# A change to a kernel

A Trainium2 kernel in raw Bass. Each change is traced through the code before it is run; then its result is given, and at the end why.

## The inputs

From the reference program:

~~~python
kernel_name = 'mk_metaformer_d4_conv_nchw256_r4_b13ede'
~~~

The reference program's inputs, by name, type and shape:

~~~text
x: float32 [4, 64, 16, 16]
L0_conv_fc_w: float32 [64, 64]
L0_conv_fc_b: float32 [64]
L0_conv_dist_w: float32 [16, 64]
L0_conv_bn_gamma: float32 [64]
L0_conv_bn_beta: float32 [64]
L0_ffn_router_w: float32 [8, 64]
L0_ffn_w1: float32 [8, 682, 64]
L0_ffn_w2: float32 [8, 64, 682]
L0_ffn_w3: float32 [8, 682, 64]
L1_conv_Wq: float32 [64, 64]
L1_conv_Wk: float32 [16, 64]
L1_conv_Wv: float32 [16, 64]
L1_conv_gamma_q: float32 [64]
L1_conv_beta_q: float32 [64]
L1_conv_gamma_v: float32 [16]
L1_conv_beta_v: float32 [16]
L1_conv_pos_w: float32 [16, 1, 7, 7]
L1_conv_pos_b: float32 [16]
L1_ffn_Wr: float32 [64, 8]
L1_ffn_br: float32 [8]
L1_ffn_W1: float32 [8, 64, 128]
L1_ffn_b1: float32 [8, 128]
L1_ffn_W2: float32 [8, 128, 64]
L1_ffn_b2: float32 [8, 64]
L1_ffn_gamma: float32 [64]
L1_ffn_beta: float32 [64]
L2_conv_w_qkv: float32 [384, 64, 3, 3]
L2_conv_head_scale: float32 [8]
L2_conv_w_out: float32 [64, 128, 1, 1]
L2_conv_gamma: float32 [64]
L2_conv_beta: float32 [64]
L2_ffn_gate_w: float32 [64, 8]
L2_ffn_gate_b: float32 [8]
L2_ffn_w1: float32 [8, 64, 256]
L2_ffn_b1: float32 [8, 256]
L2_ffn_w2: float32 [8, 256, 64]
L2_ffn_b2: float32 [8, 64]
L3_conv_w_l: float32 [32, 64, 3, 3]
L3_conv_s_l: float32 [32]
L3_conv_o_l: float32 [32]
L3_conv_w_r: float32 [32, 64, 3, 3]
L3_conv_s_r: float32 [32]
L3_conv_o_r: float32 [32]
L3_conv_w_t: float32 [32, 64, 3, 3]
L3_conv_s_t: float32 [32]
L3_conv_o_t: float32 [32]
L3_conv_w_b: float32 [32, 64, 3, 3]
L3_conv_s_b: float32 [32]
L3_conv_o_b: float32 [32]
L3_conv_w2: float32 [64, 32, 3, 3]
L3_conv_s2: float32 [64]
L3_conv_o2: float32 [64]
L3_conv_w1: float32 [64, 64, 1, 1]
L3_conv_s1: float32 [64]
L3_conv_o1: float32 [64]
L3_ffn_W_gat: float32 [64, 16]
L3_ffn_att_src: float32 [4, 4]
L3_ffn_att_dst: float32 [4, 4]
L3_ffn_b_gat: float32 [16]
L3_ffn_ln_gamma: float32 [16]
L3_ffn_ln_beta: float32 [16]
L3_ffn_W1: float32 [4, 64, 128]
L3_ffn_b1: float32 [4, 128]
L3_ffn_W2: float32 [4, 128, 64]
L3_ffn_b2: float32 [4, 64]
L3_ffn_edge_index: int32 [2, 262144]
~~~

## The kernel

This version passes the check below. Parts that the changes do not touch are left out, as marked.

~~~python
from contextlib import ExitStack
import numpy as np
import concourse.bass as bass
from concourse import mybir
F32 = mybir.dt.float32
F32R = mybir.dt.float32r
F16 = mybir.dt.float16
I32 = mybir.dt.int32
ALU = mybir.AluOpType
ACT = mybir.ActivationFunctionType
AX = mybir.AxisListType
P = 128
C = 64
B, HH, WW = 4, 16, 16
N = HH * WW
T = B * N
NB = T // P
HALF = 512
# ... lines 19 to 21 left out
        self.sem, self.n, self.base = sem, 0, 0
# ... lines 23 to 31 left out
class Shared:
    def __init__(self, nc, ctx):
        self.nc, self.ctx, self.sems, self.norms, self.backs, self.pads = nc, ctx, {}, 0, 0, 0
        self.dve_step = Chain(self.sem("dve_step"))
        self.act_step = Chain(self.sem("act_step"))
        sb = lambda name, shape: ctx.enter_context(nc.sbuf_tensor(name, shape, F32))
        self.X = sb("X", [P, NB, C])
# ... lines 39 to 43 left out
        self.Y = sb("Y", [C, T])
        self.Y2 = sb("Y2", [P, HALF])
        self.ident = sb("ident", [P, P])
        self.PS = ctx.enter_context(nc.psum_tensor("PS", [P, 8, HALF], F32))
    def sem(self, name):
        if name not in self.sems:
            self.sems[name] = self.nc.alloc_semaphore(name)
        return self.sems[name]
    def retire(self):
        kept = ("dve_step", "act_step", "norm_", "y_", "padded_zero", "early_")
        done = [n for n in self.sems if not n.startswith(kept)]
# ... lines 55 to 60 left out
    do = lambda ins: m.dve_step(v, ins)
# ... lines 62 to 75 left out
def norm_scalar(a, m, padded=None):
    k = m.norms + 1
    a.wait_ge(m.sem("norm_var"), k)
    a.activation(m.stat[:, 2, :], m.stat[:, 1, :], ACT.Sqrt).then_inc(m.sem("norm_dev"), 1)
    for h in range(2):
        a.wait_ge(m.sem("norm_turned"), 2 * (k - 1) + h + 1)
        a.copy(m.XT[0:C, h * HALF:(h + 1) * HALF], m.PS[0:C, h, :]).then_inc(m.sem("norm_xt"), 1)
    if padded is not None:
        a.wait_ge(m.sem("padded_zero"), m.pads + 1)
        for low in range(2):
            for b in range(B):
                src = m.PS[0:C, b // 2, (b % 2) * N:(b % 2 + 1) * N].rearrange("c (h w) -> c h w", h=HH)
                a.copy(padded[low * C:(low + 1) * C, b, 1 - low:1 - low + HH, 1:1 + WW], src).then_inc(m.sem("norm_pad"), 1)
def norm_tensor(t, m):
    k = m.norms + 1
    t.wait_ge(m.sem("norm_out"), k)
    for j in range(NB):
        last = t.transpose(m.PS[0:C, j // 4, (j % 4) * P:(j % 4 + 1) * P], m.Xn[:, j, :], m.ident[:])
        if j % 4 == 3:
            last.then_inc(m.sem("norm_turned"), 1)
    t.wait_ge(m.sem("norm_xt"), 2 * k)
def back_tensor(t, m, stacked=False):
    t.wait_ge(m.sem("y_ready"), m.backs + 1)
    if stacked:
        for j in range(NB // 2):
            last = t.transpose(m.PS[:, 7, j * P:(j + 1) * P], m.Y2[:, j * P:(j + 1) * P], m.ident[:])
    else:
        for j in range(NB):
            last = t.transpose(m.PS[:, 7, j * C:(j + 1) * C], m.Y[:, j * P:(j + 1) * P], m.ident[0:C, 0:C])
    last.then_inc(m.sem("y_turned"), 1)
# ... lines 106 to 114 left out
def batch_stats_vector(v, m, rows, src, stats, agg, eps, gamma, beta, scale, shift, tag):
    do = lambda ins: m.dve_step(v, ins)
    for j, s in enumerate(src):
        do(v.bn_stats(stats[0:rows, j, :], s))
    do(v.bn_aggr(agg[0:rows, 0:2], stats[0:rows, 0:len(src), :]))
    v.tensor_scalar(agg[0:rows, 2:3], agg[0:rows, 1:2], eps, None, ALU.add).then_inc(m.sem(tag + "_var"), 1)
    v.wait_ge(m.sem(tag + "_dev"), 1)
    do(v.reciprocal(agg[0:rows, 4:5], agg[0:rows, 3:4]))
    do(v.tensor_tensor(scale, gamma, agg[0:rows, 4:5], ALU.mult))
    do(v.tensor_tensor(agg[0:rows, 5:6], agg[0:rows, 0:1], scale, ALU.mult))
    v.tensor_tensor(shift, beta, agg[0:rows, 5:6], ALU.subtract).then_inc(m.sem(tag + "_affine"), 1)
    v.wait_ge(m.sem(tag + "_affine"), 1)
def batch_stats_scalar(a, m, rows, agg, tag):
    a.wait_ge(m.sem(tag + "_var"), 1)
    a.activation(agg[0:rows, 3:4], agg[0:rows, 2:3], ACT.Sqrt).then_inc(m.sem(tag + "_dev"), 1)
def softmax_vector(v, m, p, rows, blocks, mx, tag, k):
    do = lambda ins: m.dve_step(v, ins)
    shape = [rows, blocks, 8]
# ... lines 133 to 143 left out
    do = lambda ins: m.dve_step(v, ins)
# ... lines 145 to 149 left out
        do(v.match_replace(out=marked[:, b, 0:wide + 8 - keep], in_to_replace=top8[:, b, :],
                           in_values=p16[:, b, 0:wide + 8 - keep], imm_value=-2 * BIG))
# ... lines 152 to 156 left out
        block = ctx.enter_context(nc.Block())
        @block.sync
        def _(sp):
            sp.dma_start(m.ident[:], w["ident"]).then_inc(loaded, 16)
            sp.dma_start(xc[:].rearrange("c (b n) -> c b n", b=B), w["x"]).then_inc(loaded, 16)
            sp.dma_start(m.XT[C:C + 1, :], w["ones"]).then_inc(loaded, 16)
            sp.wait_ge(loaded, 48)
        @block.tensor
        def _(t):
            t.wait_ge(loaded, 48)
            for j in range(NB):
                last = t.transpose(m.PS[:, 0, j * C:(j + 1) * C], xc[:, j * P:(j + 1) * P], m.ident[0:C, 0:C])
            last.then_inc(m.sem("x_turned"), 1)
        @block.vector
        def _(v):
            v.wait_ge(m.sem("x_turned"), 1)
            m.dve_step(v, v.tensor_copy(m.X[:], m.PS[:, 0, :].rearrange("p (n c) -> p n c", n=NB)))
# ... lines 174 to 176 left out
        block = ctx.enter_context(nc.Block())
        @block.tensor
        def _(t):
            for j in range(NB):
                last = t.transpose(m.PS[0:C, j // 4, (j % 4) * P:(j % 4 + 1) * P], m.X[:, j, :], m.ident[:])
            last.then_inc(m.sem("out_turned"), 1)
        @block.vector
        def _(v):
            v.wait_ge(m.sem("out_turned"), 1)
            v.tensor_copy(xc[:].rearrange("c (k f) -> c k f", k=2), m.PS[0:C, 0:2, :]).then_inc(m.sem("out_ready"), 1)
        @block.sync
        def _(sp):
            sp.wait_ge(m.sem("out_ready"), 1)
            sp.dma_start(out, xc[:].rearrange("c (b n) -> c b n", b=B)).then_inc(m.sem("stored"), 16)
            sp.wait_ge(m.sem("stored"), 16)
EMB, NEAR = 16, 24
# ... lines 193 to 197 left out
        sb = lambda name, shape: ctx.enter_context(nc.sbuf_tensor("l0c_" + name, shape, F32))
        dist_w, fc_w, bn = sb("dist_w", [C, EMB]), sb("fc_w", [C + 1, C]), sb("bn", [C, 2])
# ... lines 200 to 208 left out
        stats, agg, aff = sb("stats", [C, 2, 6]), sb("agg", [C, 8]), sb("aff", [C, 2])
        sig, lo = sb("sig", [C, T]), sb("lo", [C, T])
        S = lambda name: m.sem("l0c_" + name)
        ew.whole(nc, ctx)
        block = ctx.enter_context(nc.Block())
        @block.sync
        def _(sp):
            sp.dma_start(dist_w[:], w["l0_dist_w"]).then_inc(S("w"), 16)
            sp.dma_start(fc_w[:], w["l0_fc_w"]).then_inc(S("w"), 16)
            sp.dma_start(bn[:], w["l0_bn"]).then_inc(S("w"), 16)
            sp.wait_ge(S("w"), 48)
            ew.load(sp, w)
        @block.gpsimd
        def _(g):
            ew.ready(g)
            for k, buf in enumerate((left, right)):
                if k:
                    g.wait_ge(S("minus"), 2 * k)
                g.memset(buf[:], 0.0).then_inc(S("minus"), 1)
                g.wait_ge(S("minus"), 2 * k + 1)
                at = 64 if buf is left else 32
                g.memset(buf[at:at + EMB, :], -1.0).then_inc(S("minus"), 1)
            g.wait_ge(S("minus"), 4)
            ew.split(g)
# ... lines 233 to 377 left out
            v.tensor_tensor(m.Y[:], lo[:], sig[:], ALU.mult).then_inc(m.sem("y_ready"), 1)
# ... lines 379 to 382 left out
HP = -(-HID // -(-HID // P))
# ... lines 384 to 388 left out
        sb = lambda name, shape, dt=F32: ctx.enter_context(nc.sbuf_tensor("l0w_" + name, shape, dt))
# ... lines 390 to 395 left out
        sb = lambda name, shape: ctx.enter_context(nc.sbuf_tensor("l0w_" + name, shape, F32))
        self.raw = [sb(f"raw{s}", [2 * C, 2, HID]) for s in range(RAWS)]
        self.w2 = sb("w2", [P, E0, len(HT), C])
    def sem(self, name):
        return self.m.sem("early_" + name)
    def load(self, sp, w):
        S, full, tail = self.sem, HT[:-1], HT[-1]
# ... lines 403 to 419 left out
        S = self.sem
# ... lines 421 to 431 left out
def l0_ffn_stage(nc, m, w, ew):
    with ExitStack() as ctx:
        sb = lambda name, shape, dt=F32: ctx.enter_context(nc.sbuf_tensor("l0f_" + name, shape, dt))
# ... lines 435 to 443 left out
        S = lambda name: m.sem("l0f_" + name)
        NJ = len(HT)
        steps = [(e, h, j) for e in range(E0) for h in range(2) for j in range(NJ)]
# ... lines 447 to 459 left out
        block = ctx.enter_context(nc.Block())
# ... lines 461 to 533 left out
            t.wait_ge(m.sem("y_ready"), m.backs + 1)
# ... lines 535 to 539 left out
        def _(a):
# ... lines 541 to 546 left out
            def high(q):
# ... lines 548 to 652 left out
def l1_conv_stage(nc, m, w):
    with ExitStack() as ctx:
        sb = lambda name, shape, dt=F32: ctx.enter_context(nc.sbuf_tensor("l1c_" + name, shape, dt))
# ... lines 656 to 669 left out
        stats = sb("stats", [P, 7, 2, 6])
        agg6, aff6, agg7, aff7 = sb("agg6", [P, 6, 8]), sb("aff6", [P, 6, 2]), sb("agg7", [VD, 1, 8]), sb("aff7", [VD, 1, 2])
        S = lambda name: m.sem("l1c_" + name)
        rows_of = lambda j: VD if j == 0 else P
        bank = lambda j: 2 + 2 * (j % 3)
        block = ctx.enter_context(nc.Block())
# ... lines 676 to 706 left out
        def _(t):
# ... lines 708 to 724 left out
            for g in range(2):
                for b in range(B):
                    dst = m.PS[:, 2 + 2 * g + b // 2, (b % 2) * N:(b % 2 + 1) * N]
# ... lines 728 to 739 left out
        def _(a):
# ... lines 741 to 754 left out
            for b in range(B):
                img = m.PS[0:VD, bank(0) + b // 2, (b % 2) * N:(b % 2 + 1) * N].rearrange("c (h w) -> c h w", h=HH)
                ins = a.activation(vimg[:, b, PAD1:PAD1 + HH, PAD1:PAD1 + WW], img, ACT.Identity, bias=aff7[:, 0, 1:2], scale=aff7[:, 0, 0:1])
# ... lines 758 to 777 left out
            for g in range(2):
                a.wait_ge(S("pos"), g + 1)
                for b in range(B):
                    a.activation(lam[:, g, b * N:(b + 1) * N], m.PS[:, 2 + 2 * g + b // 2, (b % 2) * N:(b % 2 + 1) * N], ACT.Identity,
                                 bias=lc[:, g, b:b + 1]).then_inc(S("lam"), 1)
        @block.vector
        def _(v):
# ... lines 785 to 789 left out
            def statistics(j, agg):
# ... lines 791 to 794 left out
                rows = rows_of(j)
                for h in range(2):
                    src = proj[:, j - 1, h * HALF:(h + 1) * HALF] if j else m.PS[0:rows, bank(0) + h, :]
# ... lines 798 to 834 left out
            v.tensor_copy(m.Y[:].rearrange("c (k f) -> c k f", k=2), m.PS[0:C, 0:2, :]).then_inc(m.sem("y_ready"), 1)
# ... lines 836 to 840 left out
def l1_ffn_stage(nc, m, w):
    with ExitStack() as ctx:
        sb = lambda name, shape, dt=F32: ctx.enter_context(nc.sbuf_tensor("l1f_" + name, shape, dt))
# ... lines 844 to 851 left out
        ones = sb("ones", [B, B])
# ... lines 853 to 860 left out
        R = sb("R", [P, NB, C])
        S = lambda name: m.sem("l1f_" + name)
        nw = 8
        steps = [(h, e) for e in range(E1) for h in range(2)]
        block = ctx.enter_context(nc.Block())
        @block.sync
        def _(sp):
            for k in range(2):
                sp.dma_start(raw[k * C:(k + 1) * C, :, :], w["l1_w1"]).then_inc(S("raw"), 16)
            for dst, src in ((wr, "l1_wr"), (br, "l1_br"), (b1, "l1_b1"), (w2, "l1_w2"), (b2, "l1_b2"),
                             (lnw, "l1_ln"), (pickb, "pick4"), (ones, "ones4")):
                sp.dma_start(dst[:], w[src]).then_inc(S("w"), 16)
        @block.gpsimd
        def _(g):
            g.memset(zero[:], 0.0).then_inc(S("zero"), 1)
            g.memset(zeros[:], 0.0).then_inc(S("zeros"), 1)
            g.wait_ge(S("zeros"), 1)
            g.wait_ge(S("raw"), 32)
            for k in range(2):
                part = slice(k * E1 // 2, (k + 1) * E1 // 2)
                shape = [2 * C, E1 // 2, F1]
                g.tensor_tensor(hi[:, part, :], raw[:, part, :], zeros[:, 0:1].unsqueeze(2).broadcast_to(shape), ALU.add).then_inc(S("hi"), 1)
                g.wait_ge(S("hi"), k + 1)
                g.tensor_tensor(lo[:, part, :], raw[:, part, :], hi[:, part, :], ALU.subtract).then_inc(S("split"), 1)
        @block.tensor
        def _(t):
# ... lines 887 to 897 left out
            t.wait_ge(S("w"), 16 * nw)
# ... lines 899 to 902 left out
            t.matmul(m.PS[0:B, 4, 0:E1], ones[:], rt[:, 0, 0:E1], start=True, stop=True).then_inc(S("load"), 1)
# ... lines 904 to 923 left out
        def _(a):
            def gelu(j):
                h, e = steps[j]
                a.wait_ge(S("up"), j + 1)
                a.activation(hid[:, j, :], m.PS[:, 2 + j % 2, :], ACT.Gelu, bias=b1[:, e:e + 1]).then_inc(S("hid"), 1)
            norm_scalar(a, m)
            a.wait_ge(m.sem("norm_xt"), 2 * m.norms + 2)
            a.copy(xs[0:C, :], m.XT[0:C, :]).then_inc(S("xs"), 1)
# ... lines 932 to 934 left out
            a.activation(rt[:, 0, 0:E1], rt[:, 0, 0:E1], ACT.Exp).then_inc(S("top_exp"), 1)
            a.wait_ge(S("gate_wide"), 1)
            a.copy(gateT[:], m.PS[0:E1, 4, 0:B]).then_inc(S("gateT"), 1)
# ... lines 938 to 942 left out
            for s in range(2):
                ins = a.activation(m.Y2[:, s * N:(s + 1) * N], m.PS[:, 0, s * N:(s + 1) * N], ACT.Identity, bias=b2g[:, s:s + 1])
                ins.then_inc(m.sem("y_ready"), 1) if s else m.act_step(a, ins)
            a.wait_ge(S("var"), 1)
            a.activation(m.stat[:, 2, :], m.stat[:, 1, :], ACT.Sqrt).then_inc(S("dev"), 1)
        @block.vector
        def _(v):
            do = lambda ins: m.dve_step(v, ins)
            norm_vector(v, m, 1e-5)
            v.wait_ge(S("w"), 16 * nw)
            v.wait_ge(m.sem("norm_xt"), 2 * m.norms + 2)
            do(v.tensor_reduce(mean[:], m.XT[0:C, :].rearrange("c (b n) -> c b n", b=B), AX.X, ALU.add))
            v.tensor_scalar(mean[:], mean[:], 1.0 / N, None, ALU.mult).then_inc(S("mean"), 1)
            v.wait_ge(S("xs"), 1)
            v.tensor_tensor(xs[C:2 * C, :], m.XT[0:C, :], xs[0:C, :], ALU.subtract).then_inc(S("xs"), 1)
# ... lines 958 to 965 left out
            do(v.reciprocal(cap[:], cap[:]))
# ... lines 967 to 971 left out
            do(v.tensor_reduce(mx[:], rt[:, :, 0:E1], AX.X, ALU.max))
            v.tensor_tensor(rt[:, 0, 0:E1], rt[:, 0, 0:E1], mx[:].broadcast_to([B, E1]), ALU.subtract).then_inc(S("less_top"), 1)
            v.wait_ge(S("top_exp"), 1)
            do(v.tensor_tensor(rt[:, 0, 0:E1], rt[:, 0, 0:E1], mark[:, 0, 0:E1], ALU.mult))
            do(v.tensor_reduce(mx[:], rt[:, :, 0:E1], AX.X, ALU.add))
            do(v.reciprocal(mx[:], mx[:]))
# ... lines 978 to 980 left out
            for b in range(B):
                ins = v.tensor_tensor(w2g[:, b], w2[:], over(gateW[:, b, :], [F1, E1, C]), ALU.mult)
                ins.then_inc(S("w2g"), 1) if b == B - 1 else do(ins)
# ... lines 984 to 987 left out
            do(v.tensor_tensor(view(R), view(m.Xn), turned, ALU.add))
            do(v.tensor_reduce(mean8, R[:], AX.X, ALU.add))
            do(v.tensor_scalar(mean8, mean8, 1.0 / C, None, ALU.mult))
            do(v.tensor_tensor(R[:], R[:], over(mean8, full), ALU.subtract))
            do(v.tensor_tensor(m.sq[:], R[:], R[:], ALU.mult))
            do(v.tensor_reduce(var8, m.sq[:], AX.X, ALU.add))
            v.tensor_scalar(var8, var8, 1.0 / C, 1e-5, ALU.mult, ALU.add).then_inc(S("var"), 1)
            v.wait_ge(S("dev"), 1)
            do(v.reciprocal(rdev8, dev8))
            do(v.tensor_tensor(R[:], R[:], over(rdev8, full), ALU.mult))
            do(v.tensor_tensor(R[:], R[:], lnw[:, 0:1, :].broadcast_to(full), ALU.mult))
            do(v.tensor_tensor(R[:], R[:], lnw[:, 1:2, :].broadcast_to(full), ALU.add))
            do(v.tensor_tensor(m.X[:], m.X[:], R[:], ALU.add))
    m.norms += 1
    m.backs += 1
HEADS2, D2 = 8, 16
INNER2 = HEADS2 * D2
PADH, PADW = HH + 2, WW + 2
TAPS = [(dy, dx) for dy in range(3) for dx in range(3)]
PAIRS = [(dy, dx) for dy in (0, 2) for dx in range(3)]
# ... lines 1008 to 1018 stand in the diff
        ones, smooth = sb("ones", [P, QUAD]), sb("smooth", [P, 1])
        rz = sb("rz", [P, 2, N])
        xp = sb("xp", [P, B, PADH, PADW])
# ... lines 1022 to 1162 stand in the diff
            g_.wait_ge(m.sem("padded_zero"), m.pads + 1)
# ... lines 1164 to 1179 stand in the diff
            do(v.reciprocal(hs[:], hs[:]))
            do(v.tensor_scalar(hs[:], hs[:], 0.4 - 0.003, 0.003, ALU.mult, ALU.add))
            do(v.tensor_tensor(hs[:], hs[:], hs[:], ALU.mult))
            do(v.tensor_scalar(hs[:], hs[:], -2.0, None, ALU.mult))
# ... lines 1184 to 1222 stand in the diff
    m.backs += 1
    m.pads += 1
E2, F2 = 8, 256
CAP2 = float(-(-T * 5 // (4 * E2)))
FLT_MAX = float(np.finfo(np.float32).max)
def l2_ffn_stage(nc, m, w):
    with ExitStack() as ctx:
        sb = lambda name, shape, dt=F32: ctx.enter_context(nc.sbuf_tensor("l2f_" + name, shape, dt))
        gw = sb("gw", [C + 1, E2])
        raw, w2, b1, b2 = sb("raw", [2 * C, E2, F2]), sb("w2", [P, E2, 2, C]), sb("b1", [P, E2, 2]), sb("b2", [E2, C])
        hi, lo = sb("hi", [2 * C, E2, F2], F32R), sb("lo", [2 * C, E2, F2], F32R)
        xs = sb("xs", [2 * C, T], F32R)
        zeros = sb("zeros", [2 * C, 2])
        prob, top8, mark = sb("prob", [P, NB, 16]), sb("top8", [P, NB, 8]), sb("mark", [P, NB, 16])
        mx, oh, chosen = sb("mx", [P, NB]), sb("oh", [P, NB, E2]), sb("chosen", [P, NB, E2], I32)
        prb, kept = sb("prb", [P, NB]), sb("kept", [P, NB])
        ohT, one, count = sb("ohT", [E2, T]), sb("one", [E2, T]), sb("count", [E2, T])
        hid = sb("hid", [P, 4, HALF])
        y, flag = sb("y", [P, NB, C]), sb("flag", [P, NB, C], I32)
        fill = sb("fill", [P, 3, NB, C])
        S = lambda name: m.sem("l2f_" + name)
        steps = [(e, h, j) for e in range(E2) for h in range(2) for j in range(2)]
        blocks = lambda bank: m.PS[:, bank, :].rearrange("p (n c) -> p n c", n=NB)
        full = [P, NB, C]
        block = ctx.enter_context(nc.Block())
        @block.sync
        def _(sp):
            for r in range(2):
                sp.dma_start(raw[r * C:(r + 1) * C, :, :], w["l2_w1"]).then_inc(S("raw"), 16)
            for dst, src in ((gw, "l2_gw"), (b1, "l2_b1"), (w2, "l2_w2"), (b2, "l2_b2")):
                sp.dma_start(dst[:], w[src]).then_inc(S("w"), 16)
        @block.gpsimd
        def _(g):
            g.memset(zeros[:], 0.0).then_inc(S("zeros"), 1)
            g.wait_ge(S("zeros"), 1)
            g.wait_ge(S("raw"), 32)
            for e in range(E2):
                g.tensor_tensor(hi[:, e, :], raw[:, e, :], zeros[:, 0:1].broadcast_to([2 * C, F2]), ALU.add).then_inc(S("hi"), 1)
                g.wait_ge(S("hi"), e + 1)
                g.tensor_tensor(lo[:, e, :], raw[:, e, :], hi[:, e, :], ALU.subtract).then_inc(S("split"), 1)
        @block.tensor
        def _(t):
            norm_tensor(t, m)
# ... lines 1266 to 1269 left out
            def up(q):
                e, h, j = steps[q]
# ... lines 1272 to 1309 left out
        def _(a):
            norm_scalar(a, m)
            a.wait_ge(m.sem("norm_xt"), 2 * m.norms + 2)
            a.copy(xs[0:C, :], m.XT[0:C, :]).then_inc(S("xs"), 1)
            softmax_scalar(a, m, prob[:, :, 0:E2], "l2f", 1)
            a.wait_ge(S("w"), 64)
            for q, (e, h, j) in enumerate(steps):
# ... lines 1317 to 1319 left out
                a.activation(hid[:, q % 4, :], m.PS[:, 2 + q % 4, :], ACT.Relu, bias=b1[:, e, j:j + 1]).then_inc(S("hid"), 1)
                if q == 12:
                    a.wait_ge(S("oh_turned"), 1)
                    a.wait_ge(S("keptT"), 1)
                    a.copy(ohT[:].rearrange("e (k f) -> e k f", k=2), m.PS[0:E2, 0:2, :]).then_inc(S("ohT"), 1)
        @block.vector
        def _(v):
            do = lambda ins: m.dve_step(v, ins)
            norm_vector(v, m, 1e-5)
            v.wait_ge(m.sem("norm_xt"), 2 * m.norms + 2)
            v.wait_ge(S("xs"), 1)
            v.tensor_tensor(xs[C:2 * C, :], m.XT[0:C, :], xs[0:C, :], ALU.subtract).then_inc(S("xs"), 1)
# ... lines 1332 to 1367 left out
PER = EDGES // P
SEGS = 8
SEGW = T // SEGS
KB = SEGW // P
AGO = 4 // KB
GROUPS = 8
PACKS = 5
# ... lines 1375 to 1377 left out
class Codes:
    def __init__(self, nc, ctx, m):
        sb = lambda name, shape, dt=F32: ctx.enter_context(nc.sbuf_tensor("l3k_" + name, shape, dt))
# ... lines 1381 to 1388 left out
    def sem(self, name):
        return self.m.sem("l3k_" + name)
# ... lines 1391 to 1394 left out
        S, do, edge, code, key = self.sem, lambda ins: self.m.dve_step(v, ins), self.edge, self.code, self.key
        v.wait_ge(S("w"), 32)
        do(v.tensor_scalar(key[:], edge[:, 1, :], float(T), 1.0, ALU.mult, ALU.add))
        do(v.scalar_tensor_tensor(out=code[:], in0=edge[:, 0, :], scalar=float(T - 1), in1=key[:], op0=ALU.min, op1=ALU.add))
# ... lines 1399 to 1403 left out
        do(v.scalar_tensor_tensor(out=key[:], in0=code[:], scalar=float(SEGS * CODES), in1=code[:], op0=ALU.is_le, op1=ALU.mult))
# ... lines 1405 to 1419 left out
    def pack_vector(self, v):
        S, do, m = self.sem, lambda ins: self.m.dve_step(v, ins), self.m
# ... lines 1422 to 1431 left out
        R = v.value_load(self.packs[0:1, 0:1], min_val=1, max_val=PACKS - 1)
# ... lines 1433 to 1445 left out
        do(v.scalar_tensor_tensor(out=top[:, 0:1], in0=top[:, 1:2], scalar=float(PACKS), in1=top[:, 0:1], op0=ALU.is_gt, op1=ALU.mult))
# ... lines 1447 to 1451 left out
def l3_conv(nc, m, w, codes):
    with ExitStack() as ctx:
        sb = lambda name, shape: ctx.enter_context(nc.sbuf_tensor("l3c_" + name, shape, F32))
        w4, w2, w1 = sb("w4", [P, len(PAIRS), P]), sb("w2", [P, 9, C]), sb("w1", [C, C])
        so4, so = sb("so4", [P, 2]), sb("so", [C, 4])
        xp, pp = sb("xp", [P, B, PADH, PADW]), sb("pp", [P, B, PADH, PADW])
        seq, keep, top = sb("seq", [P, T]), sb("keep", [P, T]), sb("top", [P, T])
        x2 = sb("x2", [C, T])
        S = lambda name: m.sem("l3c_" + name)
        nw = 6
        block = ctx.enter_context(nc.Block())
# ... lines 1463 to 1470 left out
        def _(sp):
            for dst, src in ((w4, "l3_w4"), (w2, "l3_w2"), (w1, "l3_w1"), (so4, "l3_so4"), (so, "l3_so"), (keep, "keep")):
                sp.dma_start(dst[:], w[src]).then_inc(S("w"), 16)
            codes.load(sp, w)
        @block.gpsimd
        def _(g):
            g.memset(xp[:], 0.0).then_inc(m.sem("padded_zero"), 1)
            g.wait_ge(m.sem("padded_zero"), m.pads + 1)
            g.memset(pp[:], 0.0).then_inc(S("pp_zero"), 1)
# ... lines 1480 to 1482 left out
            t.wait_ge(m.sem("norm_pad"), 2 * B * (m.pads + 1))
# ... lines 1484 to 1517 left out
        def _(v):
# ... lines 1519 to 1525 left out
            for br in range(4):
                r = slice(MID * br, MID * (br + 1))
                for b in range(B):
                    ins = v.tensor_copy(pp[r, b, 1:1 + HH, 1:1 + WW], order(top, br, b, 1).rearrange("p b h w -> p (b h) w"))
# ... lines 1530 to 1533 left out
            v.tensor_scalar(m.Y[:], m.Y[:], 0.0, None, ALU.max).then_inc(m.sem("y_ready"), 1)
# ... lines 1535 to 1538 left out
def l3_edges(nc, m, w, codes, count, countT, wg, vecs):
    with ExitStack() as ctx:
        sb = lambda name, shape, dt=F32: ctx.enter_context(nc.sbuf_tensor("l3e_" + name, shape, dt))
# ... lines 1542 to 1547 left out
        S = lambda name: m.sem("l3e_" + name)
        block = ctx.enter_context(nc.Block())
        @block.sync
        def _(sp):
            sp.dma_start(iota[:], w["iota"]).then_inc(S("w"), 16)
            for dst, src in ((wg, "l3_wg"), (vecs, "l3_vecs")):
                sp.dma_start(dst[:], w[src]).then_inc(m.sem("l3f_w"), 16)
        @block.vector
        def _(v):
# ... lines 1557 to 1561 left out
            R = v.value_load(codes.rounds[0:1, 0:1], min_val=1, max_val=PER // 8)
# ... lines 1563 to 1597 left out
        def _(t):
            t.wait_ge(S("const"), 1)
            R = t.value_load(codes.rounds[0:1, 0:1], min_val=1, max_val=PER // 8)
            for s in range(SEGS):
                if s >= AGO:
                    t.wait_ge(S("count"), 2 * KB * (s - AGO + 1))
                bank = lambda k, h: m.PS[:, 2 * KB * (s % AGO) + 2 * k + h, :]
                flags = dict(skip_group_check=True)
                for k in range(KB):
                    for h in range(2):
                        t.matmul(bank(k, h), zero[:, 0:P], zero[:], start=True, stop=False, **flags)
                    at = (KB * s + k) * P
# ... lines 1610 to 1636 left out
        def _(a):
            a.wait_ge(S("const"), 1)
            a.wait_ge(S("w"), 16)
            R = a.value_load(codes.rounds[0:1, 0:1], min_val=1, max_val=PER // 8)
# ... lines 1641 to 1683 left out
def l3_attend(nc, m, w, ctx, count, countT, wg, vecs):
    sb = lambda name, shape: ctx.enter_context(nc.sbuf_tensor("l3f_" + name, shape, F32))
# ... lines 1686 to 1697 left out
    low, neg = sb("low", [P, NB, HEADS3]), sb("neg", [P, NB, HEADS3])
# ... lines 1699 to 1703 left out
    agg, sq = sb("agg", [P, NB, HF3]), sb("sq16", [P, NB, HF3])
# ... lines 1705 to 1708 left out
    S = lambda name: m.sem("l3f_" + name)
    steps = [(h, e) for h in range(2) for e in range(E3)]
    expert = m.PS[:, 2:6, :].rearrange("p k (n e c) -> p (k n) e c", n=2, e=E3)
    acc = m.PS[:, 6:8, :].rearrange("p k (n h e) -> p (k n) h e", n=NB // 2, h=HEADS3)
    block = ctx.enter_context(nc.Block())
    block_of = lambda i, u: bass.ds(2 * i + u // HEADS3, 1)
    head = lambda u: u % HEADS3
# ... lines 1716 to 1718 left out
    def _(sp):
        sp.dma_start(ring[0:16, 0, :], w["pick16"]).then_inc(S("picks"), 16)
        sp.dma_start(ring[0:8, 1, 0:HALF], w["pick8"]).then_inc(S("picks"), 16)
        for dst, src in ((w1[:], w["l3_fw1"]), (b1[:], w["l3_fb1"]), (w2[:], w["l3_fw2"]), (b2[:], w["l3_fb2"].unsqueeze(0))):
            sp.dma_start(dst, src).then_inc(S("experts_w"), 16)
# ... lines 1724 to 1832 left out
        do = lambda ins: m.dve_step(v, ins)
# ... lines 1834 to 1840 left out
        heads = agg[:].rearrange("p n (h e) -> p n h e", h=HEADS3)
# ... lines 1842 to 1858 left out
        do(v.scalar_tensor_tensor(out=top[:], in0=top[:], scalar=SLOPE, in1=top[:], op0=ALU.mult, op1=ALU.max))
# ... lines 1860 to 1881 left out
        def turn(i, u, last=False):
# ... lines 1883 to 1948 left out
    for j, (dy, dx) in enumerate(PAIRS):
        for low in range(2):
# ... lines 1951 to 1999 left out
    qkv = a["L2_conv_w_qkv"].reshape(3, INNER2, C, 3, 3)
    w["l2_wqkv"] = tap_pairs(qkv.transpose(3, 4, 2, 0, 1)).reshape(P, len(PAIRS), 3, P)
    wo = np.zeros((2, 4, QUAD, C), f)
# ... lines 2003 to 2045 left out
~~~

## The check

Each version is built for the chip and then run in the instruction-level simulator with its race detector on. The run must end, and the outputs must be finite and agree with the reference within bounds. A version can fail by a data race, a semaphore race, a deadlock, NaN or inf, wrong values, a read of memory that it has not written, or a refusal by the build. The simulator fills memory that was never written with NaN and refuses most reads of bytes that still belong to an earlier tile.

## Change 1, to the kernel above

~~~diff
--- before.py
+++ after.py
@@ -1008,11 +1008,10 @@
 QUAD = 32
 def l2_conv_stage(nc, m, w):
     with ExitStack() as ctx:
-        sb = lambda name, shape: ctx.enter_context(nc.sbuf_tensor("l2c_" + name, shape, F32))
+        sb = lambda name, shape, dt=F32: ctx.enter_context(nc.sbuf_tensor("l2c_" + name, shape, dt))
         wqkv, wo, bn = sb("wqkv", [P, len(PAIRS), 3, P]), sb("wo", [P, 2, C]), sb("bn", [P, 2])
         hs, parity = sb("hs", [P, HEADS2]), sb("parity", [P, 2])
-        head = sb("head", [P, HEADS2, P])
-        head8 = sb("head8", [P, HEADS2])
+        same = sb("same", [P, 2, P])
         dis = sb("dis", [P, 2 * N])
         far = sb("far", [P, HEADS2, 2 * N])
         pb = sb("pb", [P, HEADS2, 2 * N])
@@ -1022,141 +1021,32 @@
         q, q2, k2 = sb("q", [P, T]), sb("q2", [P, T]), sb("k2", [P, T])
         kz = sb("kz", [P, 2, T])
         vc, vt = sb("vc", [P, T]), sb("vt", [P, NB, HEADS2, QUAD])
-        kn, qn = sb("kn", [P, NB, HEADS2]), sb("qn", [P, HEADS2, T])
-        qslot = [sb(f"qslot{s}", [P, N]) for s in range(2)]
-        kslot = [sb(f"kslot{s}", [P, 2, N]) for s in range(2)]
-        vslot = [sb(f"vslot{s}", [P, 2, HEADS2, QUAD]) for s in range(2)]
-        R = 4
-        den, wgt, att = sb("den", [P, R, 2 * N]), sb("wgt", [P, R, 2 * N]), sb("att", [P, R, 2 * N])
+        row, sign = sb("row", [P, 4]), sb("sign", [P, 2, 2])
+        root, root_hi, root_b = sb("root", [P, 2, T]), sb("root_hi", [P, 2, T], F32R), sb("root_b", [P, 2, T])
+        norms = [sb("kn", [P, 2, T], F32R), sb("qn", [P, 2, T], F32R)]
+        R, W = 4, 2
+        den, wgt, att = sb("den", [P, R, 2, 2 * N]), sb("wgt", [P, W, 2, 2 * N]), sb("att", [P, R, 2, 2 * N])
         o = sb("o", [P, 2, T])
         stats, agg, aff = sb("stats", [P, 2, 6]), sb("agg", [P, 8]), sb("aff", [P, 2])
         S = lambda name: m.sem("l2c_" + name)
-        nw = 8
-        steps = [(s, g) for s in range(2) for g in range(HEADS2)]
-        n = len(steps)
+        nw = 6 + 16
+        quads = [(p, b) for p in range(2) for b in range(B)]
+        n = 2 * len(quads)
+        head_of = lambda r, p: 2 * r + p
+        heads = lambda x, u: x[:, head_of(2 * (u % 2), quads[u // 2][0]):head_of(2 * (u % 2) + 1, quads[u // 2][0]) + 1:2, :]
+        roots = [(x, p) for x in range(2) for p in range(2)]
+        root_bank = lambda c: (6, 0)[c % 2]
         block = ctx.enter_context(nc.Block())
         @block.sync
         def _(sp):
-            for dst, src in ((hs, "l2_hs"), (dis, "dis"), (wqkv, "l2_wqkv"), (parity, "parity"), (head, "head"), (head8, "head8"),
-                             (wo, "l2_wo"), (bn, "l2_bn")):
-                sp.dma_start(dst[:], w[src]).then_inc(S("w"), 16)
-        @block.tensor
-        def _(t):
-            norm_tensor(t, m)
-            t.wait_ge(m.sem("norm_pad"), 2 * B * (m.pads + 1))
-            t.wait_ge(S("w"), 16 * nw)
-            for z in range(3):
-                for h in range(2):
-                    for j, (dy, dx) in enumerate(PAIRS):
-                        last = t.matmul(m.PS[:, 2 * z + h, :], wqkv[:, j, z, :], xp[:, 2 * h:2 * h + 2, dy:dy + HH, dx:dx + WW],
-                                        start=(j == 0), stop=(j == len(PAIRS) - 1))
-                    last.then_inc(S("qkv"), 1)
-            t.wait_ge(S("pb"), HEADS2)
-            t.wait_ge(S("ones"), 2)
-            for g in range(HEADS2):
-                for j in range(2):
-                    last = t.matmul(m.PS[QUAD * (g % 4):QUAD * (g % 4 + 1), 6, (g // 4) * N:(g // 4 + 1) * N], ones[:], pb[:, g, j * N:(j + 1) * N],
-                                    start=(j == 0), stop=(j == 1))
-            last.then_inc(S("z"), 1)
-            t.wait_ge(S("k_done"), 4)
-            for j in range(NB):
-                last = t.matmul(m.PS[:, 7, j * HEADS2:(j + 1) * HEADS2], k2[:, j * P:(j + 1) * P], head8[:], start=True, stop=True)
-            last.then_inc(S("kn_ps"), 1)
-            t.wait_ge(S("q_done"), 2)
-            t.wait_ge(S("vc"), 1)
-            for j in range(NB):
-                last = t.transpose(m.PS[:, 2 + j // 4, (j % 4) * P:(j % 4 + 1) * P], vc[:, j * P:(j + 1) * P], m.ident[:])
-            last.then_inc(S("v_turned"), 1)
-            for g in range(HEADS2):
-                for h in range(2):
-                    u = 2 * g + h
-                    if u >= 2:
-                        t.wait_ge(S("qn"), u - 1)
-                    t.matmul(m.PS[:, u % 2, :], head[:, g, :], q2[:, h * HALF:(h + 1) * HALF], start=True, stop=True).then_inc(S("qn_ps"), 1)
-            t.wait_ge(S("qn"), 2 * HEADS2)
-            t.wait_ge(S("vt"), 2)
-            t.wait_ge(S("rz"), 1)
-            with t.Fori(0, B // 2) as i:
-                def scores(u):
-                    s, g = steps[u]
-                    r = slice(QUAD * (g // 2), QUAD * (g // 2 + 1))
-                    if g == 0:
-                        t.wait_ge(S("slot"), 6 * i + (3 * s + 3))
-                    if u >= R:
-                        t.wait_ge(S("att"), n * i + (u - R + 1))
-                    for z in range(2):
-                        last = t.matmul(m.PS[:, u % R, z * N:(z + 1) * N], kslot[s][r, g % 2, z * P:(z + 1) * P], qslot[s][r, :],
-                                        start=True, stop=True, tile_position=(QUAD * (g // 2), 0))
-                    last.then_inc(S("scores"), 1)
-                def values(u):
-                    s, g = steps[u]
-                    t.wait_ge(S("att"), n * i + (u + 1))
-                    r = QUAD * (g % 4)
-                    for z in range(2):
-                        last = t.matmul(m.PS[r:r + QUAD, 4 + 2 * s + g // 4, 0:N], vslot[s][:, z, g, :], att[:, u % R, z * N:(z + 1) * N],
-                                        start=(z == 0), stop=(z == 1), tile_position=(0, r))
-                    last.then_inc(S("values"), 1)
-                for u in range(n):
-                    scores(u)
-                    if u >= 2:
-                        values(u - 2)
-                values(n - 2)
-                values(n - 1)
-                t.wait_ge(S("o"), 2 * i + 2)
-            for z in range(2):
-                for h in range(2):
-                    last = t.matmul(m.PS[h * C:(h + 1) * C, h, :], wo[:, z, :], o[:, z, h * HALF:(h + 1) * HALF], start=(z == 0), stop=(z == 1))
-            last.then_inc(S("out"), 1)
-            t.wait_ge(S("out_turn"), 1)
-            back_tensor(t, m)
-        @block.scalar
-        def _(a):
-            norm_scalar(a, m, xp)
-            a.wait_ge(S("w"), 16 * nw)
-            a.activation(hs[:], hs[:], ACT.Exp, scale=-1.0).then_inc(S("minus_exp"), 1)
-            a.wait_ge(S("far"), HEADS2)
-            for g in range(HEADS2):
-                a.activation(pb[:, g], far[:, g], ACT.Exp).then_inc(S("pb"), 1)
-            a.wait_ge(S("qkv"), 2)
-            a.activation(q2[:].rearrange("p (k f) -> p k f", k=2), m.PS[:, 0:2, :], ACT.Square).then_inc(S("q_done"), 1)
-            a.wait_ge(S("qkv"), 4)
-            for z in range(2):
-                a.activation(kz[:, z, :].rearrange("p (k f) -> p k f", k=2), m.PS[:, 2:4, :], ACT.Copy, scale=parity[:, z:z + 1]).then_inc(S("k_done"), 1)
-            a.activation(k2[:].rearrange("p (k f) -> p k f", k=2), m.PS[:, 2:4, :], ACT.Square).then_inc(S("k_done"), 2)
-            a.wait_ge(S("ones"), 2)
-            a.wait_ge(S("kn_ps"), 1)
-            a.activation(kn[:].rearrange("p z g -> p (z g)"), m.PS[:, 7, 0:NB * HEADS2], ACT.Sqrt, bias=smooth[:, 0:1]).then_inc(S("kn"), 1)
-            for u in range(2 * HEADS2):
-                a.wait_ge(S("qn_ps"), u + 1)
-                a.activation(qn[:, u // 2, (u % 2) * HALF:(u % 2 + 1) * HALF], m.PS[:, u % 2, :], ACT.Sqrt, bias=smooth[:, 0:1]).then_inc(S("qn"), 1)
-            a.wait_ge(S("kn"), 1)
-            a.wait_ge(S("qn"), 2 * HEADS2)
-            a.preload_act_table_set("natural_log_exp_and_others")
-            with a.Fori(0, B // 2) as i:
-                def logs(u):
-                    s, g = steps[u]
-                    if u >= R:
-                        a.wait_ge(S("wgt"), n * i + (u - R + 1))
-                    for z in range(2):
-                        a.activation(den[:, u % R, z * N:(z + 1) * N], qn[:, g, bass.ds((2 * i + s) * N, N)], ACT.Ln, bias=smooth[:, 0:1],
-                                     scale=kn[:, bass.ds(4 * i + (2 * s + z), 1), g]).then_inc(S("den"), 1)
-                def weight(u):
-                    a.wait_ge(S("exponent"), n * i + (u + 1))
-                    if u >= R:
-                        a.wait_ge(S("att"), n * i + (u - R + 1))
-                    a.activation(wgt[:, u % R, :], den[:, u % R, :], ACT.Exp).then_inc(S("wgt"), 1)
-                for u in range(n):
-                    logs(u)
-                    if u >= 2:
-                        weight(u - 2)
-                weight(n - 2)
-                weight(n - 1)
-                a.wait_ge(S("wgt"), n * i + n)
-                a.wait_ge(S("att"), n * i + n)
-            batch_stats_scalar(a, m, C, agg, "l2c_bn")
-            a.wait_ge(m.sem("l2c_bn_affine"), 1)
-            m.act_step(a, a.activation(m.Y[:], m.Y[:], ACT.Identity, bias=aff[0:C, 1:2], scale=aff[0:C, 0:1]))
-            a.activation(m.Y[:], m.Y[:], ACT.Relu).then_inc(m.sem("y_ready"), 1)
+            for dst, src in ((hs, "l2_hs"), (dis, "dis"), (parity, "parity"), (wqkv, "l2_wqkv"), (bn, "l2_bn")):
+                sp.dma_start(dst[:], w[src]).then_inc(S("w_first" if src in ("l2_hs", "dis", "parity") else "w"), 16)
+            for p in range(2):
+                for r in range(4):
+                    g = head_of(r, p)
+                    rows = slice(QUAD * r, QUAD * (r + 1))
+                    sp.dma_start(same[:, p, rows], w["head"][:, g, 0:QUAD]).then_inc(S("w"), 16)
+                    sp.dma_start(wo[rows, p, :], w["l2_wo"][QUAD * (g % 4):QUAD * (g % 4 + 1), g // 4, :]).then_inc(S("w"), 16)
         @block.gpsimd
         def _(g_):
             g_.memset(xp[:], 0.0).then_inc(m.sem("padded_zero"), 1)
@@ -1164,16 +1054,164 @@
             g_.memset(vt[:], 0.0).then_inc(S("vt_zero"), 1)
             g_.wait_ge(S("vt_zero"), 1)
             g_.wait_ge(S("far"), HEADS2)
-            with g_.Fori(0, B // 2) as i:
-                for u, (s, g) in enumerate(steps):
-                    d = den[:, u % R, :]
-                    g_.wait_ge(S("den"), 2 * n * i + (2 * u + 2))
-                    g_.tensor_tensor(d, far[:, g, :], d, ALU.subtract).then_inc(S("exponent"), 1)
+            for u in range(n):
+                g_.wait_ge(S("log"), u + 1)
+                g_.tensor_tensor(den[:, u % R], heads(far, u), den[:, u % R], ALU.subtract).then_inc(S("exponent"), 1)
+        @block.tensor
+        def _(t):
+            norm_tensor(t, m)
+            t.wait_ge(m.sem("norm_pad"), 2 * B * (m.pads + 1))
+            t.wait_ge(S("w"), 16 * (2 + 16))
+            def conv(z, h, bank):
+                for j, (dy, dx) in enumerate(PAIRS):
+                    last = t.matmul(m.PS[:, bank, :], wqkv[:, j, z, :], xp[:, 2 * h:2 * h + 2, dy:dy + HH, dx:dx + WW],
+                                    start=(j == 0), stop=(j == len(PAIRS) - 1))
+                last.then_inc(S("conv"), 1)
+            def norm_rows(c):
+                x, p = roots[c]
+                t.wait_ge(S("squares"), x + 1)
+                if c >= 2:
+                    t.wait_ge(S("root"), c - 1)
+                for h in range(2):
+                    last = t.matmul(m.PS[:, root_bank(c) + h, :], same[:, p, :], (k2, q2)[x][:, h * HALF:(h + 1) * HALF], start=True, stop=True)
+                last.then_inc(S("sums"), 1)
+            conv(1, 0, 0)
+            conv(1, 1, 1)
+            t.wait_ge(S("pb"), HEADS2)
+            t.wait_ge(S("ones"), 1)
+            for g in range(HEADS2):
+                r, p = g // 2, g % 2
+                for j in range(2):
+                    last = t.matmul(m.PS[QUAD * r:QUAD * (r + 1), 5, p * N:(p + 1) * N], ones[:], pb[:, g, j * N:(j + 1) * N],
+                                    start=(j == 0), stop=(j == 1), tile_position=(0, QUAD * r))
+            last.then_inc(S("z"), 1)
+            conv(0, 0, 2)
+            norm_rows(0)
+            conv(0, 1, 3)
+            t.wait_ge(S("k_done"), 2)
+            norm_rows(1)
+            conv(2, 0, 4)
+            norm_rows(2)
+            t.wait_ge(S("rz"), 1)
+            conv(2, 1, 5)
+            norm_rows(3)
+            def sums(u):
+                p, b = quads[u // 2]
+                t.wait_ge(S("norms"), 2 if p == 0 else 4)
+                if u:
+                    t.wait_ge(S("log"), u)
+                else:
+                    t.wait_ge(S("vc"), 1)
+                for z in range(2):
+                    for r in (2 * (u % 2), 2 * (u % 2) + 1):
+                        rows = slice(QUAD * r, QUAD * r + 4)
+                        at = b * N + z * P
+                        last = t.matmul(m.PS[:, 4 + r % 2, z * N:(z + 1) * N], norms[0][rows, p, at:at + P], norms[1][rows, p, b * N:(b + 1) * N],
+                                        start=True, stop=True, tile_position=(QUAD * r, 0))
+                last.then_inc(S("den"), 1)
+            def scores(k):
+                p, b = quads[k]
+                if k:
+                    t.wait_ge(S("att"), 2 * k)
+                else:
+                    t.wait_ge(S("vt"), 2)
+                    t.wait_ge(S("q_done"), 1)
+                    t.wait_ge(S("root"), 4)
+                for z in range(2):
+                    for r in range(4):
+                        rows = slice(QUAD * r, QUAD * (r + 1))
+                        at = b * N + z * P
+                        last = t.matmul(m.PS[:, r, z * N:(z + 1) * N], kz[rows, p, at:at + P], q[rows, b * N:(b + 1) * N],
+                                        start=True, stop=True, tile_position=(QUAD * r, 0))
+                last.then_inc(S("scores"), 1)
+            def values(k):
+                p, b = quads[k]
+                t.wait_ge(S("att"), 2 * k + 2)
+                if k >= 2:
+                    t.wait_ge(S("o"), k - 1)
+                for z in range(2):
+                    for r in range(4):
+                        last = t.matmul(m.PS[QUAD * r:QUAD * (r + 1), 6 + k % 2, 0:N], vt[:, 2 * b + z, head_of(r, p), :],
+                                        att[:, (2 * k + r // 2) % R, r % 2, z * N:(z + 1) * N],
+                                        start=(z == 0), stop=(z == 1), tile_position=(0, QUAD * r))
+                last.then_inc(S("values"), 1)
+            t.wait_ge(S("vc"), 1)
+            t.wait_ge(S("q_done"), 1)
+            for j in range(NB):
+                last = t.transpose(m.PS[:, 2 + j // 4, (j % 4) * P:(j % 4 + 1) * P], vc[:, j * P:(j + 1) * P], m.ident[:])
+            last.then_inc(S("v_turned"), 1)
+            for u in range(3):
+                sums(u)
+            for k in range(len(quads)):
+                scores(k)
+                if 2 * k + 3 < n:
+                    sums(2 * k + 3)
+                if k:
+                    values(k - 1)
+                if 2 * k + 4 < n:
+                    sums(2 * k + 4)
+            values(len(quads) - 1)
+            t.wait_ge(S("log"), n)
+            for h in range(2):
+                t.wait_ge(S("o"), len(quads) - 2 + 2 * h)
+                for p in range(2):
+                    last = t.matmul(m.PS[0:C, 4 + h, :], wo[:, p, :], o[:, p, h * HALF:(h + 1) * HALF], start=(p == 0), stop=(p == 1))
+                last.then_inc(S("out"), 1)
+            back_tensor(t, m)
+        @block.scalar
+        def _(a):
+            norm_scalar(a, m, xp)
+            a.wait_ge(S("w_first"), 48)
+            a.activation(hs[:], hs[:], ACT.Exp, scale=-1.0).then_inc(S("minus_exp"), 1)
+            a.wait_ge(S("far"), HEADS2)
+            for g in range(HEADS2):
+                a.activation(pb[:, g], far[:, g], ACT.Exp).then_inc(S("pb"), 1)
+            flat = lambda x: x.rearrange("p (k f) -> p k f", k=2)
+            a.wait_ge(S("conv"), 2)
+            a.activation(flat(k2[:]), m.PS[:, 0:2, :], ACT.Square).then_inc(S("squares"), 1)
+            for p in range(2):
+                a.activation(flat(kz[:, p, :]), m.PS[:, 0:2, :], ACT.Copy, scale=parity[:, p:p + 1]).then_inc(S("k_done"), 1)
+            a.wait_ge(S("ones"), 2)
+            def root_of(c):
+                x, p = roots[c]
+                a.wait_ge(S("sums"), c + 1)
+                if c >= 2:
+                    a.wait_ge(S("norms"), c - 1)
+                a.activation(flat(root[:, c % 2, :]), m.PS[:, root_bank(c):root_bank(c) + 2, :], ACT.Sqrt, bias=smooth[:, 0:1]).then_inc(S("root"), 1)
+                a.wait_ge(S("root"), c + 1)
+                a.copy(root_hi[:, c % 2, :], root[:, c % 2, :]).then_inc(S("root_hi"), 1)
+            root_of(0)
+            a.wait_ge(S("conv"), 4)
+            a.activation(flat(q2[:]), m.PS[:, 2:4, :], ACT.Square).then_inc(S("squares"), 1)
+            for c in range(1, 4):
+                root_of(c)
+            a.preload_act_table_set("natural_log_exp_and_others")
+            def log(u):
+                a.wait_ge(S("den"), u + 1)
+                if u >= R:
+                    a.wait_ge(S("wgt"), u - R + 1)
+                a.activation(den[:, u % R], m.PS[:, 4:6, :], ACT.Ln, bias=smooth[:, 0:1]).then_inc(S("log"), 1)
+            def weight(u):
+                a.wait_ge(S("exponent"), u + 1)
+                if u >= W:
+                    a.wait_ge(S("att"), u - W + 1)
+                a.activation(wgt[:, u % W], den[:, u % R], ACT.Exp).then_inc(S("wgt"), 1)
+            for u in range(3):
+                log(u)
+            for u in range(n):
+                weight(u)
+                if u + 3 < n:
+                    log(u + 3)
+            a.wait_ge(m.sem("l2c_bn_affine"), 1)
+            for h in range(2):
+                ins = a.activation(m.Y[:, h * HALF:(h + 1) * HALF], m.PS[0:C, 4 + h, :], ACT.Relu, bias=aff[0:C, 1:2], scale=aff[0:C, 0:1])
+                ins.then_inc(m.sem("y_ready"), 1) if h else m.act_step(a, ins)
         @block.vector
         def _(v):
             do = lambda ins: m.dve_step(v, ins)
             v.memset(ones[:], 1.0).then_inc(S("ones"), 1)
             v.memset(smooth[:], 1e-4).then_inc(S("ones"), 1)
+            do(v.tensor_reduce(row[:], m.ident[:].rearrange("p (r j) -> p j r", r=4)[:, 0:4, :], AX.X, ALU.add))
             norm_vector(v, m, 1e-6)
             v.wait_ge(S("minus_exp"), 1)
             do(v.tensor_scalar(hs[:], hs[:], 1.0, None, ALU.add))
@@ -1184,39 +1222,56 @@
             do(v.reciprocal(hs[:], hs[:]))
             for g in range(HEADS2):
                 v.tensor_scalar(far[:, g], dis[:], hs[:, g:g + 1], None, ALU.mult).then_inc(S("far"), 1)
-            v.wait_ge(S("qkv"), 2)
-            v.wait_ge(S("q_done"), 1)
-            v.tensor_copy(q[:].rearrange("p (k f) -> p k f", k=2), m.PS[:, 0:2, :]).then_inc(S("q_done"), 1)
-            v.wait_ge(S("qkv"), 6)
-            v.tensor_copy(vc[:].rearrange("p (k f) -> p k f", k=2), m.PS[:, 4:6, :]).then_inc(S("vc"), 1)
+            for x in range(2):
+                high = (row[:, 0:2], row[:, 0:3:2])[x]
+                low = (row[:, 2:4], row[:, 1:4:2])[x]
+                do(v.tensor_tensor(sign[:, x, 1:2], low[:, 0:1], low[:, 1:2], ALU.add))
+                do(v.tensor_tensor(sign[:, x, 0:1], high[:, 0:1], high[:, 1:2], ALU.add))
+                do(v.tensor_tensor(sign[:, x, 0:1], sign[:, x, 0:1], sign[:, x, 1:2], ALU.subtract))
             v.wait_ge(S("z"), 1)
-            v.reciprocal(rz[:].rearrange("p z n -> p (z n)"), m.PS[:, 6, :]).then_inc(S("rz"), 1)
+            v.reciprocal(rz[:].rearrange("p z n -> p (z n)"), m.PS[:, 5, :]).then_inc(S("rz"), 1)
+            def split_rows(c):
+                x, p = roots[c]
+                v.wait_ge(S("root"), c + 1)
+                if c >= 2:
+                    v.wait_ge(S("norms"), c - 1)
+                do(v.tensor_scalar(root_b[:, c % 2, :], root[:, c % 2, :], sign[:, x, 1:2], None, ALU.mult))
+                v.wait_ge(S("root_hi"), c + 1)
+                v.scalar_tensor_tensor(out=norms[x][:, p, :], in0=root_hi[:, c % 2, :], scalar=sign[:, x, 0:1], in1=root_b[:, c % 2, :],
+                                       op0=ALU.mult, op1=ALU.add).then_inc(S("norms"), 1)
+            flat = lambda x: x.rearrange("p (k f) -> p k f", k=2)
+            split_rows(0)
+            v.wait_ge(S("conv"), 4)
+            v.wait_ge(S("squares"), 2)
+            v.tensor_copy(flat(q[:]), m.PS[:, 2:4, :]).then_inc(S("q_done"), 1)
+            for c in range(1, 3):
+                split_rows(c)
+            v.wait_ge(S("conv"), 6)
+            v.tensor_copy(flat(vc[:]), m.PS[:, 4:6, :]).then_inc(S("vc"), 1)
+            split_rows(3)
             v.wait_ge(S("v_turned"), 1)
             v.wait_ge(S("vt_zero"), 1)
             for h in range(2):
                 v.tensor_copy(vt[:, 4 * h:4 * h + 4, :, 0:D2], m.PS[:, 2 + h, :].rearrange("p (z g d) -> p z g d", z=4, g=HEADS2)).then_inc(S("vt"), 1)
-            v.wait_ge(S("vt"), 2)
-            with v.Fori(0, B // 2) as i:
-                for s in range(2):
-                    v.tensor_copy(qslot[s][:], q[:, bass.ds((2 * i + s) * N, N)]).then_inc(S("slot"), 1)
-                    v.tensor_copy(kslot[s][:], kz[:, :, bass.ds((2 * i + s) * N, N)]).then_inc(S("slot"), 1)
-                    v.tensor_copy(vslot[s][:].rearrange("p z g d -> p z (g d)"), vt[:, bass.ds(4 * i + 2 * s, 2)].rearrange("p z g d -> p z (g d)")).then_inc(S("slot"), 1)
-                for u, (s, g) in enumerate(steps):
-                    v.wait_ge(S("wgt"), n * i + (u + 1))
-                    v.wait_ge(S("scores"), n * i + (u + 1))
-                    if u >= R:
-                        v.wait_ge(S("values"), n * i + (u - R + 1))
-                    v.tensor_tensor(att[:, u % R, :], wgt[:, u % R, :], m.PS[:, u % R, :], ALU.mult).then_inc(S("att"), 1)
-                    if u == HEADS2 + 3 or u == n - 1:
-                        done = (u + 1) // HEADS2 - 1
-                        v.wait_ge(S("values"), n * i + HEADS2 * (done + 1))
-                        v.tensor_tensor(o[:, :, bass.ds((2 * i + done) * N, N)], m.PS[:, 4 + 2 * done:6 + 2 * done, 0:N], rz[:], ALU.mult).then_inc(S("o"), 1)
-            v.wait_ge(S("out"), 1)
-            for h in range(2):
-                ins = v.tensor_copy(m.Y[:, h * HALF:(h + 1) * HALF], m.PS[h * C:(h + 1) * C, h, :])
-                ins.then_inc(S("out_turn"), 1) if h else do(ins)
-            v.wait_ge(S("out_turn"), 1)
-            batch_stats_vector(v, m, C, [m.Y[:, 0:HALF], m.Y[:, HALF:T]], stats, agg, 1e-5,
+            def attention(u):
+                k, a = u // 2, u % 2
+                v.wait_ge(S("wgt"), u + 1)
+                v.wait_ge(S("scores"), k + 1)
+                if k >= 2:
+                    v.wait_ge(S("values"), k - 1)
+                v.tensor_tensor(att[:, u % R], wgt[:, u % W], m.PS[:, 2 * a:2 * a + 2, :], ALU.mult).then_inc(S("att"), 1)
+            def result(k):
+                p, b = quads[k]
+                v.wait_ge(S("values"), k + 1)
+                v.tensor_tensor(o[:, p, b * N:(b + 1) * N], m.PS[:, 6 + k % 2, 0:N], rz[:, p, :], ALU.mult).then_inc(S("o"), 1)
+            for k in range(len(quads)):
+                attention(2 * k)
+                if k:
+                    result(k - 1)
+                attention(2 * k + 1)
+            result(len(quads) - 1)
+            v.wait_ge(S("out"), 2)
+            batch_stats_vector(v, m, C, [m.PS[0:C, 4, :], m.PS[0:C, 5, :]], stats, agg, 1e-5,
                                bn[0:C, 0:1], bn[0:C, 1:2], aff[0:C, 0:1], aff[0:C, 1:2], "l2c_bn")
             back_vector(v, m)
     m.norms += 1
~~~

### Trace

1. The diff, hunk by hunk.
- Hunk 1: `sb` gains `dt`; `head` and `head8` become `same`.
- Hunk 2: the slot buffers go. `row`, `sign`, `root`, `root_hi`, `root_b` and `norms` arrive; `den`, `wgt` and `att` change shape; helper lambdas and split DMA loads are new.
- Hunk 3: gpsimd, tensor and scalar programs are unrolled over 16 steps `u` and 8 quads `k`. PSUM use is banks 0-3 scores, 4-5 norm products, 6-7 values; semaphores `conv`, `squares`, `sums`, `root`, `root_hi`, `norms` and `log` are new.
- Hunk 4: the vector program gains `split_rows`, `attention` and `result`. Batch statistics now read PSUM banks 4 and 5.

2. Loads. `w_first` gets 3 x 16 = 48, and ACT waits for 48. `w` gets `wqkv`, `bn` and 2 x 4 x 2 = 16 more, so 18 x 16, which equals `16 * (2 + 16)`. `dis` has another reader: DVE reads `dis` after `minus_exp`, which follows ACT's 48. The `wo` rows take old rows `QUAD * (g % 4)` and block `g // 4` for g = 2r + p, matching the new value output at quadrant r and block p. The loads are complete before use.

3. Bank reuse early on. `conv(1, *)` fills banks 0-1; ACT squares them and makes both `kz` halves. Does `norm_rows(1)` overwrite bank 0 too soon? It follows `t.wait_ge(S("k_done"), 2)` and waits `squares` >= 1, covering all three readers. `norm_rows(2)` reuses banks 6-7 after `root` >= 1; `norm_rows(3)` reuses 0-1 after `root` >= 2. The z sums use bank 5, and `conv(2, 1, 5)` waits for `rz`. These reuses are ordered.

4. The high/low rows. `row[p, j]` is 1 where p % 32 = j. `sign[:, x, 1]` marks low rows and `sign[:, x, 0]` is high minus low. So high rows receive `root_hi`, and low rows receive root minus `root_hi`. With K rows hi,hi,lo,lo against Q rows hi,lo,hi,lo, four products add to the full product. The values agree with the old kn * qn product, up to rounding of the low part.

5. Does `t.wait_ge(S("norms"), 2 if p == 0 else 4)` cover Q's rows? `roots` is (0,0), (0,1), (1,0), (1,1), so `norms[1][:, 0]` is complete only at count 3. Count 2 alone is too small. However, `sums(0)` also waits for `vc` >= 1, and DVE issues the `vc` copy after `split_rows(2)`. The Trainium skill gives VectorE a strict FIFO and says that the next op ordinarily starts when the pipe has emptied, so completion of the `vc` copy should follow that write. The skill's warning concerns a same-engine read after write with no semaphore; here a semaphore from the later instruction is awaited by PE. This remains a possible complaint of the detector, not a certain one.

6. Ring indices. `log(u)` reuses `den[u % 4]` after `wgt` >= u - 3: u = 4 needs weight 0, and u = 15 needs weight 11. `weight(u)` reuses `wgt[u % 2]` after `att` >= u - 1. `attention(2k)` for k = 2 needs `values` >= 1, which frees slots 0 and 1; k = 7 needs `values` >= 6, freeing quad 5's slots 2 and 3. The head slice for a = 1, p = 1 is 5:8:2, giving heads 5 and 7, which match r = 2 and 3.

7. Do PE row tiles collide? `sums(u)` puts its two row tiles in banks 4 and 5, and the next `sums` waits for `log` >= u + 1. `scores` gives row r bank r. `values` uses column tiles in separate quadrants of bank 6 or 7, where open accumulation groups are independent according to the Trainium skill's PSUM page. No unordered shared bank-quadrant appears among row tiles.

8. Cycles in the main loop. At k = 0, PE does `scores(0)`, `sums(3)` after `log` 3, then `sums(4)` after `log` 4. ACT runs log 0-2, weight 0, log 3, weight 1, log 4. `scores(1)` needs `att` 2, available after weight 1. At k = 1, `sums(5)` needs `log` 5, given by log 4; `values(0)` then lets DVE do `result(0)` between attention 2 and 3. At the last quad, `scores(7)` needs `att` 14; `values(6)` precedes `result(6)`; attention 15 permits `values(7)`. The loop drains.

9. The output. h = 0 waits `o` >= 6, covering quads 0, 1, 4 and 5; h = 1 waits for 8. Bank 4 is free after `log` >= 16. `out` reaches 2 and DVE enters `batch_stats_vector` with tag `l2c_bn`.

10. Who finishes the variance? DVE executes `v.tensor_scalar(agg[0:rows, 2:3], ...).then_inc(m.sem(tag + "_var"), 1)` and then `v.wait_ge(m.sem(tag + "_dev"), 1)`. The increment of `l2c_bn_dev` is in `batch_stats_scalar`: the Sqrt activation with `.then_inc(m.sem(tag + "_dev"), 1)`. The diff removes `batch_stats_scalar(a, m, C, agg, "l2c_bn")`. The new scalar program goes from its last `log`/`weight` trip straight to `a.wait_ge(m.sem("l2c_bn_affine"), 1)`. No added line calls the helper or increments `l2c_bn_dev` otherwise.

11. Run by hand: `l2c_bn_var` = 1, `l2c_bn_dev` = 0, `l2c_bn_affine` = 0. DVE stands at dev >= 1 and cannot reach the final subtract that raises `_affine`. ACT stands at affine >= 1. PE enters `back_tensor` and stands on `y_ready`, which ACT raises only after its wait. SP and Pool have no increment left for these names. `agg[:, 3:4]` would also have no writer, but the reciprocal that reads it is never reached.

12. Ranking. The missing call stops every schedule at batch normalisation. The thin `norms` count in step 5 comes earlier, but FIFO order on DVE and the `vc` wait appear to cover it. The forecast is a deadlock: DVE waits for `l2c_bn_dev`, ACT for `l2c_bn_affine`, and PE for `y_ready`.

Verdict before the run: it deadlocks (chance of passing: 3 in 100).

### Result

The version deadlocked.

~~~text
DeadlockException: Deadlock detected!
simulate(): machine quiescent with 27 timeline(s) still parked — deadlock:
  core 0 I-4248: parked on SemWait { wait: SyncWait { sync_type: semaphore, id: 145, ant_name: Some("y_ready"), wait_mode: sem_ge_imm, wait_value: Some(5), wait_reg: None }, receive_overhead_ns: 29 }
  core 0 I-4401: parked on SemWait { wait: SyncWait { sync_type: semaphore, id: 156, ant_name: Some("l2c_bn_affine"), wait_mode: sem_ge_imm, wait_value: Some(1), wait_reg: None }, receive_overhead_ns: 8 }
  core 0 I-4587: parked on SemWait { wait: SyncWait { sync_type: semaphore, id: 158, ant_name: Some("l2c_bn_dev"), wait_mode: sem_ge_imm, wait_value: Some(1), wait_reg: None }, receive_overhead_ns: 7 }
[cut]
~~~

## Trying a fix

Steps 10 and 11 found it: I-4587 is DVE at `l2c_bn_dev` >= 1, I-4401 ACT at `l2c_bn_affine` >= 1, I-4248 PE at `y_ready` >= 5. The message is cut after these. The repair restores the removed `batch_stats_scalar` call before ACT's wait.

~~~diff
--- before.py
+++ after.py
@@ -1203,4 +1203,5 @@
                 if u + 3 < n:
                     log(u + 3)
+            batch_stats_scalar(a, m, C, agg, "l2c_bn")
             a.wait_ge(m.sem("l2c_bn_affine"), 1)
             for h in range(2):
~~~

ACT now waits for `l2c_bn_var`, writes `agg[:, 3:4]` and raises `l2c_bn_dev` to 1, so DVE can raise `l2c_bn_affine` and ACT then `y_ready`. The call adds no buffer. The run had already reached the batch statistics without a reported race, which favours the thin `norms` count of step 5. What remains is the unseen part: the values, the split rounding near the bounds, and the later stages. Chance of passing: 88 in 100.

The patched version passed the check.

The run confirms that the restored call lets all programs end and that the outputs agree within bounds; the patched version was not run on a chip. The patch cures the fault. It keeps the whole rewrite apart from that one removed line. The `norms` count in `sums` stays as the change wrote it, and it passed with the `vc` wait beside it.

## Why change 1 failed

The rule comes from the code: each awaited value needs enough issued increments to reach it that do not themselves depend on that wait. Before the change the scalar program called the helper just ahead of its affine wait, so both halves of the pair were present.

A chip would hang too, though no chip run is shown: the Trainium skill's page on debugging hangs names unsatisfiable semaphore waits as a cause.

The trace in hindsight. The forecast of a deadlock was right, by the right cause. Steps 10 and 11 decided it, and both hold.

Step 5 left a doubt on `2 if p == 0 else 4`: with p = 0 the needed `norms[1]` rows complete at count 3, and the later `vc` increment stands in for it. The patched version keeps this count and passed, so the check does not refuse it with the `vc` wait in place. The count without that wait was not run.

To carry over. When a change rewrites one engine's program, list each semaphore that any engine still awaits and find its increments in the new text. A removed helper call takes the increments inside it away too.
